# A change to a kernel

A Trainium2 kernel in Tile. Each change is traced through the code before it is run; then its result is given, and at the end why.

## The inputs

From the reference program:

~~~python
kernel_name = 'mk_perceiver_d4_seqx_r4_4fa2cb'
~~~

The reference program's inputs, by name, type and shape:

~~~text
x: float32 [2, 256, 256]
ctx_1024: float32 [2, 4096, 256]
mask_BxS2_ik0: int32 [2, 4096]
L0_xattn_q_w: float32 [256, 256]
L0_xattn_q_b: float32 [256]
L0_xattn_k_w: float32 [256, 256]
L0_xattn_k_b: float32 [256]
L0_xattn_v_w: float32 [256, 256]
L0_xattn_v_b: float32 [256]
L0_attn_w_down_q: float32 [128, 256]
L0_attn_w_down_kv: float32 [128, 256]
L0_attn_w_up_q: float32 [1024, 128]
L0_attn_w_up_k: float32 [1024, 128]
L0_attn_w_up_v: float32 [1024, 128]
L0_attn_w_out: float32 [256, 1024]
L0_attn_ln_scale: float32 [256]
L0_attn_ln_bias: float32 [256]
L0_ffn_w1: float32 [1024, 256]
L0_ffn_conv_w: float32 [1024, 1, 3]
L0_ffn_conv_b: float32 [1024]
L0_ffn_w2: float32 [256, 1024]
L1_xattn_Wq: float32 [256, 256]
L1_xattn_Wk: float32 [256, 256]
L1_xattn_Wv: float32 [256, 256]
L1_xattn_Wo: float32 [256, 256]
L1_attn_Wq: float32 [256, 256]
L1_attn_Wk: float32 [256, 256]
L1_attn_Wv: float32 [256, 256]
L1_attn_Wu: float32 [256, 256]
L1_attn_bu: float32 [256]
L1_ffn_gate_w: float32 [256, 16]
L1_ffn_gate_b: float32 [16]
L1_ffn_shared_wg: float32 [256, 128]
L1_ffn_shared_wu: float32 [256, 128]
L1_ffn_shared_wd: float32 [128, 256]
L1_ffn_experts_wg: float32 [16, 256, 128]
L1_ffn_experts_wu: float32 [16, 256, 128]
L1_ffn_experts_wd: float32 [16, 128, 256]
L2_attn_norm_w: float32 [256]
L2_attn_Wq: float32 [256, 1024]
L2_attn_Wkv: float32 [256, 2048]
L2_attn_Wout: float32 [1024, 256]
L2_attn_Wg: float32 [256, 16]
L2_ffn_W_r: float32 [256, 256]
L2_ffn_W_k: float32 [256, 256]
L2_ffn_W_v: float32 [256, 256]
L2_ffn_mu_r: float32 [256]
L2_ffn_mu_k: float32 [256]
L3_xattn_Wq: float32 [256, 256]
L3_xattn_Wk: float32 [256, 256]
L3_xattn_Wv: float32 [256, 256]
L3_xattn_Wp: float32 [256, 256]
L3_xattn_focusing_factor: float32 []
L3_attn_Wqkv: float32 [256, 768]
L3_attn_bqkv: float32 [768]
L3_attn_Wout: float32 [256, 256]
L3_attn_bout: float32 [256]
L3_ffn_wqkv: float32 [2, 256, 1536]
L3_ffn_q_scale: float32 [2, 64]
L3_ffn_k_scale: float32 [2, 64]
L3_ffn_wo: float32 [2, 512, 256]
L3_ffn_ln_g: float32 [2, 256]
L3_ffn_ln_b: float32 [2, 256]
L3_ffn_w1: float32 [2, 256, 1364]
L3_ffn_b1: float32 [2, 1364]
L3_ffn_w2: float32 [2, 682, 256]
L3_ffn_b2: float32 [2, 256]
~~~

## The kernel

This version passes the check below. Parts that the changes do not touch are left out, as marked.

~~~python
from contextlib import ExitStack, contextmanager, nullcontext
import numpy as np
import concourse.bass as bass
import concourse.tile as tile
from concourse import mybir
from concourse.masks import make_identity
F32 = mybir.dt.float32
BF16 = mybir.dt.bfloat16
I32 = mybir.dt.int32
AF = mybir.ActivationFunctionType
ALU = mybir.AluOpType
AX = mybir.AxisListType
P = 128
NB = 2
S = 256
T = NB * S
NT = T // P
D = 256
ND = D // P
NK = 4096
KC = 512
NKC = NK // KC
H = 16
DH = D // H
HP = 32
NC16 = H * HP // P
NHALF = NC16 // 2
VH = DH + 1
VW = (H - 1) * VH + HP
NG = P // HP
HID = 682
NHC = -(-HID // P)
NEG = -1e30
KEY_OFF = -1e9
MAGIC = 12582912.0
KEEP = 11
# ... lines 37 to 47 stand in the diff
    def banks(self, mm=2, sc=2, acc=2):
        assert mm + 2 * sc + acc <= 8
        with self.tc.tile_pool(name="psum", space=bass.MemoryType.PSUM, reuse_waits="tile") as pool:
            before = self.psum, self.bufs
# ... lines 52 to 62 stand in the diff
        return self.bank("acc", name)
    def sm(self, *shape, dtype=F32, tag=None, name="sm"):
        n = int(np.prod(shape))
        return self.small.tile([P, *shape], dtype, tag=tag or f"sm{n}", name=name)
    def load(self, *names):
        nc = self.nc
        t = self.weights.tile([P, 2048], F32, tag="w", name=f"w_{names[0]}")
        at, parts = 0, []
        for name in names:
            src = self.ins[name]
            n = int(np.prod(src.shape[1:]))
            letters = "abcde"[: len(src.shape) - 1]
            flat = src
            view = t[:, at : at + n]
            if len(letters) > 1:
                flat = src.rearrange(f"p {' '.join(letters)} -> p ({' '.join(letters)})")
                sizes = {c: s for c, s in zip(letters, src.shape[1:])}
                view = view.rearrange(f"p ({' '.join(letters)}) -> p {' '.join(letters)}", **sizes)
            nc.sync.dma_start(out=t[:, at : at + n], in_=flat)
            parts.append(view)
            at += n
        assert at <= 2048, (names, at)
        return parts[0] if len(parts) == 1 else parts
    def vec(self, name, pool=None):
        src = self.ins[name]
        t = (pool or self.const).tile(list(src.shape), F32, name=f"c_{name}", tag=f"c_{name}")
        self.nc.sync.dma_start(out=t, in_=src)
        return t
    def constants(self):
        nc, const = self.nc, self.const
# ... lines 93 to 98 left out
        nc.gpsimd.memset(self.mean_of, 1.0 / D)
        self.eps5 = c([P, 1], "eps5")
        nc.gpsimd.memset(self.eps5, 1e-5)
    def matmuls(self, out, pairs):
        for i, (lhsT, rhs) in enumerate(pairs):
            self.nc.tensor.matmul(out, lhsT=lhsT, rhs=rhs, start=i == 0, stop=i == len(pairs) - 1)
    def copy(self, out, in_):
        self.nc.any.tensor_copy(out, in_)
    def layernorm(self, chunks, name, gamma=None, beta=None, center=True, eps=None):
        nc = self.nc
# ... lines 109 to 127 stand in the diff
                continue
            nc.vector.scalar_tensor_tensor(
                out[:, d, :], chunks[d], gamma[:, d : d + 1], rstd, ALU.mult, ALU.mult
            )
            if beta is not None:
                nc.vector.tensor_scalar_add(out[:, d, :], out[:, d, :], beta[:, d : d + 1])
        return out
    def norm(self, x, name="h"):
        return self.layernorm([x[:, d, :] for d in range(ND)], name)
    def new_x(self, pool=None):
        return (pool or self.stream).tile([P, ND, T], F32, tag="x", name="x", bufs=2)
    def project(self, w, chunks, m):
        ps = self.mm("proj")
        self.matmuls(ps, [(w[:, d, m * P : (m + 1) * P], c) for d, c in enumerate(chunks)])
        return ps
    def add_projection(self, x, w, chunks, bias=None, more=(), pool=None):
        nc = self.nc
        new = self.new_x(pool)
        for m in range(ND):
            ps = self.project(w, chunks, m)
            if bias is None:
                nc.vector.tensor_tensor(new[:, m, :], x[:, m, :], ps, ALU.add)
            else:
                nc.vector.scalar_tensor_tensor(
                    new[:, m, :], ps, bias[:, m : m + 1], x[:, m, :], ALU.add, ALU.add
                )
            for y in more:
                nc.vector.tensor_tensor(new[:, m, :], new[:, m, :], y[:, m, :], ALU.add)
        return new
    def self_attention(self, work, qT, kT, v_of, oT, head_rows, scale, mask=None, causal=False, gates=None):
        nc = self.nc
        per = P // head_rows
        for b in range(NB):
            for c in range(qT.shape[1]):
                o = self.acc("o")
                for i0 in range(0, per, 2):
                    pT = work.tile([P, 2, 2, S], F32, tag="pT", name="pT", bufs=3)
                    for qt in range(2):
# ... lines 166 to 182 left out
                        top = self.sm(2, name="top")
# ... lines 184 to 188 left out
                        for j in range(2):
                            nc.scalar.activation(
# ... lines 191 to 193 left out
                                bias=top[:, j : j + 1],
                                scale=scale,
                                accum_out=r[:, j : j + 1],
# ... lines 197 to 219 left out
                self.copy(oT[:, c, b * S : (b + 1) * S], o[:, :S])
    def values16(self, work, wv, chunks, bias=None):
        nc = self.nc
        v = work.tile([P, NT, H, HP], F32, tag="v16", name="v16", bufs=1)
        nc.gpsimd.memset(v, 0.0)
        for t in range(NT):
            ps = self.mm("v_ps")
            self.matmuls(ps[:, :D], [(c[:, t * P : (t + 1) * P], wv[:, d, :]) for d, c in enumerate(chunks)])
            view = ps[:, :D].rearrange("p (h e) -> p h e", e=DH)
            if bias is None:
                self.copy(v[:, t, :, :DH], view)
# ... lines 231 to 262 stand in the diff
                        nc.vector.tensor_scalar_add(a.qT[:, c, :], ps, q_bias[:, c : c + 1])
                        continue
                    for b in range(NB):
                        at = slice(b * S, (b + 1) * S)
# ... lines 267 to 282 stand in the diff
        NR = NB * NKC
        self.den_row = c([P, P], "den_row")
        for g in range(NG):
            at = g * HP + DH
            nc.vector.tensor_copy(
                self.den_row[:, g * HP : (g + 1) * HP], self.ident[:, at : at + 1].to_broadcast([P, HP])
            )
        self.key_masks = self.tc.dram_tile([2, NR, KC], F32, name="key_masks")
        with self.banks(), self.tc.tile_pool(name="mask", bufs=1) as tmp:
            mi = tmp.tile([NR, KC], I32, name="mask_i", tag="mask_i")
            nc.sync.dma_start(out=mi, in_=self.ins["mask"])
            mf = tmp.tile([NR, KC], F32, name="mask_f", tag="mask_f")
            nc.vector.tensor_copy(mf, mi)
            masks = tmp.tile([NR, 2, KC], F32, name="masks", tag="masks")
            nc.vector.tensor_scalar(masks[:, 0, :], mf, 0.0, KEY_OFF, ALU.is_gt, ALU.mult)
# ... lines 298 to 303 left out
            for b in range(NB):
                for sign, base in ((1, -b * NKC), (-1, b * NKC + NKC - 1)):
                    nc.gpsimd.affine_select(
                        out=rows[:, b, :],
                        in_=rows[:, b, :],
                        pattern=[[0, P]],
                        compare_op=ALU.is_ge,
                        fill=0.0,
                        base=base,
                        channel_multiplier=sign,
# ... lines 314 to 328 left out
    def quantize_tokens(self, work, out, src, rows):
        nc = self.nc
        scale, inverse = self.sm(rows, name="scale"), self.sm(rows, name="inverse")
        nc.vector.tensor_reduce(scale, src, AX.X, ALU.max, apply_absolute_value=True)
# ... lines 333 to 338 left out
    def quantize_weights(self, work, w, n):
        nc = self.nc
        total = self.sm(1, name="w_abs")
        nc.vector.tensor_reduce(total, w, AX.X, ALU.add, apply_absolute_value=True)
        ps = self.mm("w_mean")
        nc.tensor.matmul(ps[:, :1], lhsT=self.ones, rhs=total, start=True, stop=True)
        inverse, scale = self.sm(1, name="w_inv"), self.sm(1, name="w_scale")
# ... lines 346 to 348 left out
        for at in range(0, 2048, 1024):
            part = w[:, at : at + 1024]
            self.quantize(work, part, part, scale, inverse, -1.0, 1.0)
    def to_tokens(self, out, src):
        for t2 in range(0, NT, 2):
            ps = self.mm("tok_ps")
            for t in range(2):
                for d in range(ND):
                    at = (t2 + t) * P
                    self.nc.tensor.transpose(
                        ps[:, (t * ND + d) * P : (t * ND + d + 1) * P], src[:, d, at : at + P], self.ident
                    )
            self.copy(out[:, t2 : t2 + 2, :], ps.rearrange("p (t f) -> p t f", t=2))
    def from_tokens(self, outs, src, n):
        for m in range(0, n, 4):
            k = min(4, n - m)
            ps = self.mm("feat_ps")
            for i in range(k):
                self.nc.tensor.transpose(ps[:, i * P : (i + 1) * P], src[:, (m + i) * P : (m + i + 1) * P], self.ident)
            self.copy(outs(m, k), ps[:, : k * P].rearrange("p (k t) -> p k t", k=k))
# ... lines 369 to 379 stand in the diff
        nc.sync.dma_start(out=ctx, in_=net.ins["ctxT"][b, kc])
        k = self.key_tiles[((2 * b + half) * NKC + kc) % len(self.key_tiles)]
        self.keys[b, half, kc] = k
        rows = k.rearrange("(g r) c n -> g r c n", r=HP)
# ... lines 384 to 390 stand in the diff
            if d == ND - 1:
                if self.k_bias is None:
                    nc.scalar.copy(dense, ps)
                else:
                    nc.scalar.activation(dense, ps, AF.Identity, bias=self.k_bias[:, half : half + 1])
                for i in range(H // 2):
                    g = i % NG * HP
                    nc.sync.dma_start(out=k[g : g + DH, i // NG, :], in_=dense[i * DH : (i + 1) * DH, :])
            yield
        if half:
            return
        v = self.vpool.tile([P, KC // P, VW], F32, name="xv", tag="xv")
        nc.gpsimd.memset(v, 1.0)
# ... lines 404 to 417 stand in the diff
            q0 = b * S + qt * P
            for ci in range(NHALF):
                c = half * NHALF + ci
                for i0 in range(0, NG, 2):
                    sc = self.net.sc("s1")
                    for j in range(2):
                        rows = slice((i0 + j) * HP, (i0 + j + 1) * HP)
                        nc.tensor.matmul(
                            sc[:, j, :], lhsT=self.qT[rows, c, q0 : q0 + P], rhs=k[rows, ci, :], start=True, stop=True
                        )
# ... lines 428 to 433 stand in the diff
        for qt in range(2):
            top = self.tops[qt]
            nc.vector.tensor_reduce(
                top.rearrange("p (h e) -> p h e", e=HP)[:, :, DH], mx[:, qt], AX.X, ALU.max, negate=True
            )
            tp = self.net.mm("top_ps")
            for ci in range(NHALF):
                nc.tensor.transpose(tp[:, ci * P : (ci + 1) * P], top[:, ci * P : (ci + 1) * P], self.net.ident)
# ... lines 442 to 448 stand in the diff
        def scores(ci, t2):
            c = half * NHALF + ci
            pairs = [net.sc("s2") for _ in range(2)]
            for kk in range(2):
                kt = 2 * t2 + kk
                k = self.keys[b, half, kt // (KC // P)]
                at = slice(kt % (KC // P) * P, (kt % (KC // P) + 1) * P)
                for i in range(NG):
                    rows = slice(i * HP, (i + 1) * HP)
                    nc.tensor.matmul(
                        pairs[i // 2][:, i % 2, kk * S : (kk + 1) * S],
                        lhsT=k[rows, ci, at],
                        rhs=self.qT[rows, c, b * S : (b + 1) * S],
                        start=True,
                        stop=True,
                    )
            weights[ci, t2] = []
            for sc in pairs:
                p = self.ppool.tile([P, 2, 2 * S], F32, name="p", tag="p")
                nc.scalar.activation(p, sc, AF.Exp, scale=DH**-0.5)
                weights[ci, t2].append(p)
# ... lines 470 to 475 stand in the diff
                v = self.values[b, kt // (KC // P)]
                for i in range(NG):
                    at = ((half * NHALF + ci) * NG + i) * VH
                    nc.tensor.matmul(
                        self.acc[i * HP : (i + 1) * HP, :S],
                        lhsT=v[:, kt % (KC // P), at : at + HP],
                        rhs=ps[i // 2][:, i % 2, kk * S : (kk + 1) * S],
                        start=kt == 0,
                        stop=kt == NK // P - 1,
# ... lines 485 to 496 stand in the diff
        a = self.ppool.tile([P, S], F32, name="a", tag="a", bufs=2)
# ... lines 498 to 504 stand in the diff
        if self.v_bias is not None:
            nc.vector.tensor_scalar_add(out, out, self.v_bias[:, c : c + 1])
def l0_xattn(net, x):
# ... lines 508 to 516 stand in the diff
    wuq, wuqs = net.load("L0a_wuq", "L0a_wuqs")
    wuk, wuks = net.load("L0a_wuk", "L0a_wuks")
    wout = net.load("L0a_wout")
    g, be = net.vec("L0a_g"), net.vec("L0a_b")
    h0 = net.norm(x)
    h = net.layernorm([h0[:, d, :] for d in range(ND)], "h2", gamma=g, beta=be)
    hc = [h[:, d, :] for d in range(ND)]
    NCH = 8
    with tc.tile_pool(name="l0a", bufs=1) as big, tc.tile_pool(name="l0a_w", bufs=2) as work:
        cos, sin = net.vec("rope_cos", big), net.vec("rope_sin", big)
        lat = []
        for i, w in enumerate((wdq, wdkv)):
            t = big.tile([P, T], F32, name=f"lat{i}", tag=f"lat{i}")
            net.copy(t, net.project(w, hc, 0))
# ... lines 531 to 556 left out
def l0_ffn(net, x):
# ... lines 558 to 560 left out
    NCH = 8
    with tc.tile_pool(name="l0f", bufs=1) as big, tc.tile_pool(name="l0f_w", bufs=2) as work:
# ... lines 563 to 583 left out
        for t in range(NT):
# ... lines 585 to 587 left out
                    sc[:, m // 4, (m % 4) * P : (m % 4 + 1) * P], hid[:, m, t * P : (t + 1) * P], net.ident
                )
            tok = work.tile([P, 1, 1024], F32, tag="tok", name="tok")
            net.copy(tok[:, 0, :], sc.rearrange("p a b -> p (a b)"))
            net.quantize_tokens(work, tok, tok, 1)
            net.from_tokens(lambda m, k: hidq[:, m : m + k, t * P : (t + 1) * P], tok[:, 0, :], NCH)
        return net.add_projection(x, w2, [hidq[:, c, :] for c in range(NCH)])
def l1_xattn(net, x):
# ... lines 596 to 604 stand in the diff
    with tc.tile_pool(name="sa", bufs=1) as big, tc.tile_pool(name="sa_w", bufs=2) as work:
        qk = []
        for n, (w, bias) in enumerate(((wq, qb), (wk, kb))):
            t = big.tile([P, NC16, T], F32, name=f"qk{n}", tag=f"qk{n}")
            for c in range(NC16):
                ps = net.project(w, hc, c)
                if bias is None:
                    net.copy(t[:, c, :], ps)
                else:
                    nc.vector.tensor_scalar_add(t[:, c, :], ps, bias[:, c : c + 1])
            qk.append(t)
        v = net.values16(work, wv, hc, vb)
        oT = big.tile([P, NC16, T], F32, name="oT", tag="oT")
        net.self_attention(work, qk[0], qk[1], lambda t, hd: v[:, t, hd, :], oT, HP, scale, mask=mask)
        return net.add_projection(x, wo, [oT[:, c, :] for c in range(NC16)], bias=ob)
def l1_attn(net, x):
    wq, wk = net.load("L1a_wq", "L1a_wk")
    wv, wo = net.load("L1a_wv", "L1a_wo")
    ob = net.vec("L1a_ob")
    return small_attention(net, x, net.norm(x), wq, wk, wv, wo, 1.0 / 16.0, ob=ob)
def l1_ffn(net, x):
    nc, tc, const = net.nc, net.tc, net.const
    E = 16
# ... lines 628 to 630 left out
    nc.gpsimd.iota(number, pattern=[[1, E]], base=0, channel_multiplier=0, allow_small_or_imprecise_dtypes=True)
    h = net.norm(x)
    hc = [h[:, d, :] for d in range(ND)]
    with tc.tile_pool(name="l1f", bufs=1) as big, tc.tile_pool(name="l1f_w", bufs=2) as work:
# ... lines 635 to 638 left out
        ps = net.mm("gate_ps")
# ... lines 640 to 648 left out
        weight, tops = tile3("weight"), []
        for n in range(2):
            top, first = big.tile([P, NT], F32, name=f"top{n}", tag=f"top{n}"), net.sm(NT, name="first")
# ... lines 652 to 664 left out
        total = net.sm(NT, name="total")
        nc.vector.tensor_tensor(total, tops[0][0], tops[1][0], ALU.add)
        nc.vector.reciprocal(total, total)
        for top, one in tops:
# ... lines 669 to 672 left out
        ps = net.mm("wT_ps")
# ... lines 674 to 678 left out
        accs = [net.acc("moe_acc") for _ in range(ND)]
# ... lines 680 to 706 left out
def l2_xattn(net, x):
# ... lines 708 to 710 left out
    with (
        tc.tile_pool(name="l2x", bufs=1) as big,
        tc.tile_pool(name="l2x_t", bufs=NKC + 2) as cpool,
        tc.tile_pool(name="l2x_n", bufs=3) as npool,
# ... lines 715 to 719 left out
                t = cpool.tile([P, ND, KC], F32, name="ctxT", tag="ctxT")
# ... lines 721 to 769 left out
def l2_attn(net, x):
    nc, tc, const = net.nc, net.tc, net.const
    wq, wk = net.load("L2a_wq"), net.load("L2a_wk")
    wv, wout = net.load("L2a_wv"), net.load("L2a_wout")
    wg = net.vec("L2a_wg")
    nw = net.vec("L2a_nw")
    eps = const.tile([P, 1], F32, name="eps_rms", tag="eps_rms")
# ... lines 777 to 779 left out
    hc = [h[:, d, :] for d in range(ND)]
    NCH = 8
    with tc.tile_pool(name="l2a", bufs=1) as big, tc.tile_pool(name="l2a_w", bufs=2) as work:
# ... lines 783 to 786 left out
        ps = net.mm("gate_ps")
# ... lines 788 to 825 left out
def l2_ffn(net, x):
    nc, tc = net.nc, net.tc
    wr, wk, wv = net.load("L2f_wr", "L2f_wk", "L2f_wv")
# ... lines 829 to 835 left out
    with tc.tile_pool(name="l2f", bufs=1) as big:
        mixed = [big.tile([P, ND, T], F32, name=f"mix{i}", tag=f"mix{i}") for i in range(2)]
        for m in range(ND):
            prev = shifted(net, big, h, m, f"prev{m}")
            for i in range(2):
                t = big.tile([P, T], F32, name="part", tag="part", bufs=2)
                nc.vector.tensor_scalar_mul(t, prev, rest[i][:, m : m + 1])
                nc.vector.scalar_tensor_tensor(
                    mixed[i][:, m, :], h[:, m, :], mu[i][:, m : m + 1], t, ALU.mult, ALU.add
# ... lines 845 to 847 left out
        for m in range(ND):
            ps = net.project(wr, [mixed[0][:, d, :] for d in range(ND)], m)
            nc.scalar.activation(r[:, m, :], ps, AF.Sigmoid)
            ps = net.project(wk, [mixed[1][:, d, :] for d in range(ND)], m)
            nc.scalar.activation(k[:, m, :], ps, AF.Relu)
            nc.vector.tensor_tensor(k[:, m, :], k[:, m, :], k[:, m, :], ALU.mult)
        new = net.new_x()
        for m in range(ND):
            ps = net.project(wv, [k[:, d, :] for d in range(ND)], m)
            nc.vector.tensor_tensor(r[:, m, :], r[:, m, :], ps, ALU.mult)
# ... lines 858 to 879 stand in the diff
        for sign, base in ((1, 0), (-1, DH - 1)):
            nc.gpsimd.affine_select(
                out=sb,
                in_=sb,
                pattern=[[-sign * DH, P // DH], [0, DH]],
                compare_op=ALU.is_ge,
                fill=0.0,
# ... lines 887 to 974 stand in the diff
                den = net.mm("lin_den")
                net.matmuls(den[:, :S], [(km, qT[:, m, at])])
                r = work.tile([P, S], F32, tag="rden", name="rden")
                nc.vector.tensor_scalar_add(r, den[:, :S], 1e-6)
                nc.vector.reciprocal(r, r)
                nc.vector.tensor_tensor(yT[:, m, at], ps[:, :S], r, ALU.mult)
        return net.add_projection(x, wp, [yT[:, d, :] for d in range(ND)])
def keep_if(nc, ap, sign, base, n):
    nc.gpsimd.affine_select(
        out=ap, in_=ap, pattern=[[-sign, n]], compare_op=ALU.is_ge, fill=NEG, base=base, channel_multiplier=sign
    )
def causal_mask(nc, mask, window=None):
    for qt in range(2):
        keep_if(nc, mask[:, qt, :], 1, qt * P, S)
        if window is not None:
            keep_if(nc, mask[:, qt, :], -1, window - qt * P, S)
def l3_attn(net, x):
    nc = net.nc
    wq, wk = net.load("L3a_wq", "L3a_wk")
    wv, wo = net.load("L3a_wv", "L3a_wo")
    qb, kb, vb, ob = (net.vec(f"L3a_{n}b") for n in "qkvo")
    mask = net.const.tile([P, 2, S], F32, name="band", tag="band")
    nc.gpsimd.memset(mask, 0.0)
    for qt in range(2):
# ... lines 999 to 1003 left out
def l3_ffn(net, x):
    nc, tc = net.nc, net.tc
    NH, DHL, NCH = 8, 64, 4
    y = net.norm(x)
    with tc.tile_pool(name="l3f", bufs=1) as big, tc.tile_pool(name="l3f_w", bufs=2) as work:
# ... lines 1009 to 1012 left out
        for layer in range(2):
            n = lambda name: f"L3f{layer}_{name}"
            wq, wk = net.load(n("wq"), n("wk"))
            wv, wo = net.load(n("wv"), n("wo"))
# ... lines 1017 to 1019 left out
            hc = [y[:, 0, :], shifted(net, work, y, 1, "shift_a")]
# ... lines 1021 to 1037 left out
            hc = [h[:, d, :] for d in range(ND)]
# ... lines 1039 to 1067 left out
def rotated(net, work, out, t, ps, scale, table):
    nc = net.nc
    NH, E = 8, 64
    heads = lambda ap: ap.rearrange("p (h e) -> p h e", e=E)
    wide = lambda ap: ap.unsqueeze(1).to_broadcast([P, NH, ap.shape[-1]])
    sq = work.tile([P, NH * E], F32, tag="sq", name="sq")
# ... lines 1074 to 1083 left out
    half = E // 2
    cos, sin = table[:, t % 2, 0, :], table[:, t % 2, 1, :]
    for to, of in ((slice(0, half), slice(half, E)), (slice(half, E), slice(0, half))):
# ... lines 1087 to 1090 left out
BLOCKS = [
# ... lines 1092 to 1094 left out
    l1_xattn,
# ... lines 1096 to 1099 left out
    l2_ffn,
    l3_xattn,
    l3_attn,
    l3_ffn,
]
def perceiver(tc, ins, out):
    with ExitStack() as ctx:
        net = Net(tc, ctx, ins, out)
# ... lines 1108 to 1120 stand in the diff
def head_rows(w):
    out = np.zeros((*w.shape[:-1], H, HP), w.dtype)
    out[..., :DH] = w.reshape(*w.shape[:-1], H, DH)
    return out.reshape(*w.shape[:-1], H * HP)
def per_partition(v):
    return v.reshape(-1, P).T
def head_bias(v, row, value):
    out = np.zeros((H, HP), np.float32)
    if v is not None:
        out[:, :DH] = v.reshape(H, DH)
# ... lines 1131 to 1144 left out
def xpos_tables():
    half = np.arange(0, 64, 2, dtype=np.float32)
# ... lines 1147 to 1150 left out
    base = (half + np.float32(0.4 * 64)) / np.float32(1.4 * 64)
    power = (t - S // 2) / np.float32(64)
    scale = base[None, :] ** power[:, None]
    scale = np.concatenate([scale, scale], -1)
# ... lines 1155 to 1158 left out
def layouts(i):
    a = {}
    a["xT"] = by_rows(i["x"].reshape(T, D).T)
    ctx = i["ctx_1024"]
# ... lines 1163 to 1205 left out
    wq, wk, wv = np.split(i["L3_attn_Wqkv"], 3, -1)
# ... lines 1207 to 1233 left out
    ins = {
        name: nc.dram_tensor(f"in_{name}", a.shape, mybir.dt.from_np(a.dtype), kind="ExternalInput").ap()
        for name, a in arrays.items()
    }
# ... lines 1238 to 1242 left out
~~~

## The check

Each version is built for the chip and then run in the instruction-level simulator with its race detector on. The run must end, and the outputs must be finite and agree with the reference within bounds. A version can fail by a data race, a semaphore race, a deadlock, NaN or inf, wrong values, a read of memory that it has not written, or a refusal by the build. The simulator fills memory that was never written with NaN and refuses most reads of bytes that still belong to an earlier tile. Tile gives a tile its slot at its first write; tiles of one tag take their slots in the order in which the code first writes them, while other ready work may be reordered; a deadlock over slots is found when the kernel is built.

## Change 1, to the kernel above

~~~diff
--- before.py
+++ after.py
@@ -37,11 +37,12 @@
 class Net:
     def __init__(self, tc, ctx, ins, out):
         self.tc, self.nc, self.ins, self.out = tc, tc.nc, ins, out
-        self.psum, self.bufs = None, {}
+        self.psum, self.temp, self.bufs = None, None, {}
+        self.turn, self.acc_in_use = False, False
         pool = lambda name, **k: ctx.enter_context(tc.tile_pool(name=name, **k))
         self.const = pool("const", bufs=1)
         self.stream = pool("stream", bufs=2)
-        self.weights = pool("weights", bufs=4)
+        self.weights = pool("weights", bufs=3)
         self.small = pool("small", bufs=6)
         self.constants()
     @contextmanager
@@ -52,11 +53,18 @@
             self.psum, self.bufs = pool, dict(mm=mm, sc=sc, acc=acc)
             yield
             self.psum, self.bufs = before
+    @contextmanager
+    def stage(self):
+        with self.banks(), self.tc.tile_pool(name="temp", bufs=2, reuse_waits="tile") as self.temp:
+            yield
     def bank(self, tag, name):
         shape = [P, 2, 512] if tag == "sc" else [P, 512]
         return self.psum.tile(shape, F32, tag=tag, name=name, bufs=self.bufs[tag])
     def mm(self, name="mm"):
-        return self.bank("mm" if self.bufs["mm"] else "acc", name)
+        return self.bank("mm", name)
+    def spare(self, name):
+        self.turn = not self.turn and not self.acc_in_use
+        return self.bank("acc" if self.turn else "mm", name)
     def sc(self, name="sc"):
         return self.bank("sc", name)
     def acc(self, name="acc"):
@@ -109,19 +117,19 @@
         if center:
             mean = self.mm("mean")
             self.matmuls(mean, [(self.mean_of, x) for x in chunks])
-            xc = self.stream.tile([P, ND, T], F32, tag="xc", name="xc", bufs=1)
+            xc = self.temp.tile([P, ND, T], F32, tag="xc", name="xc", bufs=1)
             for d in range(ND):
                 nc.vector.tensor_tensor(xc[:, d, :], chunks[d], mean, ALU.subtract)
             chunks = [xc[:, d, :] for d in range(ND)]
-        sq = self.stream.tile([P, ND, T], F32, tag="sq", name="sq", bufs=1)
+        sq = self.temp.tile([P, ND, T], F32, tag="sq", name="sq", bufs=1)
         for d in range(ND):
             nc.scalar.activation(sq[:, d, :], chunks[d], AF.Square)
         var = self.mm("var")
         self.matmuls(var, [(self.mean_of, sq[:, d, :]) for d in range(ND)])
-        rstd = self.stream.tile([P, T], F32, tag="rstd", name="rstd")
+        rstd = self.temp.tile([P, T], F32, tag="rstd", name="rstd")
         nc.scalar.activation(rstd, var, AF.Sqrt, bias=self.eps5 if eps is None else eps)
         nc.vector.reciprocal(rstd, rstd)
-        out = self.stream.tile([P, ND, T], F32, tag=name, name=name, bufs=1)
+        out = self.temp.tile([P, ND, T], F32, tag=name, name=name, bufs=1)
         for d in range(ND):
             if gamma is None:
                 nc.vector.tensor_tensor(out[:, d, :], chunks[d], rstd, ALU.mult)
@@ -231,32 +239,22 @@
             else:
                 nc.vector.tensor_tensor(v[:, t, :, :DH], view, bias.rearrange("p (h e) -> p h e", e=DH), ALU.add)
         return v
-    def context_attention(self, x, h, q_bias, k_bias, v_bias, wq, wk, wv, wo, layer, alive=None):
+    def context_attention(self, x, q_bias, k_bias, v_bias, wq, wk, wv, wo, layer, alive=None):
         nc, tc = self.nc, self.tc
         with (
-            self.banks(mm=0, sc=3, acc=2),
+            tc.manual_schedule(engines={mybir.EngineType.PE}),
             tc.tile_pool(name="xa", bufs=1) as big,
             tc.tile_pool(name="xa_ctx", bufs=2) as cpool,
-            tc.tile_pool(name="xa_v", bufs=NKC + 2) as vpool,
-            tc.tile_pool(name="xa_p", bufs=4) as ppool,
         ):
-            a = ContextAttention(self, layer, cpool, vpool, ppool)
-            a.qT = big.tile([P, NC16, T], F32, name="xa_qT", tag="qT")
-            a.aT = big.tile([P, NC16, T], F32, name="xa_aT", tag="aT")
+            a = ContextAttention(self, layer, big, cpool)
             a.wk, a.wv, a.k_bias, a.v_bias = wk, wv, k_bias, v_bias
-            for i in range(2):
-                t = big.tile([P, NHALF * P], F32, name=f"xa_top{i}", tag=f"top{i}")
-                nc.gpsimd.memset(t, 0.0)
-                a.tops.append(t)
-            for i in range(NKC + 2):
-                t = big.tile([P, NHALF, KC], F32, name=f"xa_k{i}", tag=f"k{i}")
-                nc.gpsimd.memset(t, 1.0)
-                a.key_tiles.append(t)
             units = [(b, half) for b in range(NB) for half in range(2)]
             chunks = iter([a.project_keys(*u, kc) for u in units for kc in range(NKC)])
-            with tc.manual_schedule(engines={mybir.EngineType.PE}):
-                for _ in range(2):
-                    run(next(chunks))
+            with self.stage():
+                begun = [next(chunks) for _ in range(2)]
+                for chunk in begun:
+                    run(chunk, ND)
+                h = self.norm(x)
                 for c in range(NC16):
                     ps = self.project(wq, [h[:, d, :] for d in range(ND)], c)
                     if alive is None:
@@ -267,16 +265,29 @@
                         nc.vector.tensor_scalar(
                             a.qT[:, c, at], ps[:, at], q_bias[:, c : c + 1], alive[:, b : b + 1], ALU.add, ALU.mult
                         )
-                for b, half in units:
+            with (
+                self.banks(mm=1, sc=3, acc=1),
+                tc.tile_pool(name="xa_v", bufs=NKC + 1) as vpool,
+                tc.tile_pool(name="xa_p", bufs=4) as ppool,
+                tc.tile_pool(name="focus", bufs=3) as fpool,
+            ):
+                a.vpool, a.ppool = vpool, ppool
+                for chunk in begun:
+                    run(chunk)
+                focused = self.focus.take_in(layer, fpool)
+                for (b, half), n_in in zip(units, (2, 3, 1, 2)):
                     mx = self.small.tile([P, 2, H // 2, NKC], F32, tag="mx", name="mx", bufs=2)
+                    aside = self.focus.project(n_in)
                     for kc in range(NKC):
-                        more = next(chunks, iter(())) if kc + 1 < NKC else iter(())
-                        a.first_scores(b, half, kc, mx, more)
-                    more = next(chunks, iter(()))
-                    run(more, ND)
+                        more = next(chunks, iter(())) if kc + 2 <= NKC else iter(())
+                        a.first_scores(b, half, kc, mx, more, aside, n_in)
+                    run(aside)
                     a.shift_queries(b, half, mx)
-                    a.weigh(b, half, more)
-            return self.add_projection(x, wo, [a.aT[:, c, :] for c in range(NC16)])
+                    a.weigh(b, half, chunks, focused)
+                run(focused)
+                self.focus.add_up()
+            with self.stage():
+                return self.add_projection(x, wo, [a.aT[:, c, :] for c in range(NC16)])
     def context_constants(self):
         nc, const = self.nc, self.const
         c = lambda shape, name, dtype=F32: const.tile(shape, dtype, name=name, tag=name)
@@ -369,11 +380,125 @@
 def run(steps, n=None):
     for _ in steps if n is None else zip(range(n), steps):
         pass
+FOCUS_STEPS = DH + 1
+class Focus:
+    def __init__(self, net):
+        self.net, self.nc = net, net.nc
+        const, nc = net.const, net.nc
+        src = net.ins["L3x_wkv"]
+        self.wkv = const.tile(list(src.shape), F32, name="wkv", tag="wkv")
+        nc.sync.dma_start(out=self.wkv, in_=src)
+        self.power = net.vec("L3x_ff")
+        self.eps = const.tile([P, 1], F32, name="eps6", tag="eps6")
+        nc.gpsimd.memset(self.eps, 1e-6)
+        self.rank0 = const.tile([P, DH], BF16, name="rank0", tag="rank0")
+        nc.gpsimd.iota(
+            self.rank0, pattern=[[-1, DH]], base=DH - 1, channel_multiplier=0, allow_small_or_imprecise_dtypes=True
+        )
+        self.kv = [const.tile([P, ND, P + 1], F32, name=f"kv{b}", tag=f"kv{b}") for b in range(NB)]
+    def magnitudes(self, y, total, t, ps):
+        self.nc.scalar.activation(y[:, t, :], ps, AF.Prelu, alpha=-0.01, accum_out=total[:, t : t + 1])
+    def weigh(self, y, total):
+        nc = self.nc
+        top, norm = (self.net.sm(NT, name=n) for n in ("f_top", "f_norm"))
+        nc.scalar.activation(y, y, AF.Ln, bias=self.eps)
+        nc.gpsimd.tensor_scalar(y, y, self.power[:, 0:1], 1.0, ALU.mult, ALU.mult)
+        nc.vector.tensor_reduce(top, y, AX.X, ALU.max, negate=True)
+        for t in range(NT):
+            nc.scalar.activation(
+                y[:, t, :], y[:, t, :], AF.Exp, bias=top[:, t : t + 1], accum_out=norm[:, t : t + 1]
+            )
+        factor = self.net.sm(NT, name="f_factor", tag="f_factor")
+        nc.vector.tensor_scalar(factor, total, 1.0 / D, 1e-6, ALU.mult, ALU.add)
+        nc.vector.reciprocal(norm, norm)
+        nc.vector.tensor_tensor(factor, factor, norm, ALU.mult)
+        return factor
+    def sparsify(self, pool, y, factor):
+        nc = self.nc
+        NH = NT * H
+        w = y.rearrange("p t (h e) -> p (t h) e", e=DH)
+        rank = pool.tile([P, NH, DH], BF16, tag="rank", name="rank", bufs=1)
+        nc.vector.tensor_copy(rank, self.rank0.unsqueeze(1).to_broadcast([P, NH, DH]))
+        yield
+        for s in range(1, DH):
+            n = DH - s
+            ge = pool.tile([P, NH, DH], BF16, tag="ge", name="ge", bufs=2)
+            nc.vector.tensor_tensor(ge[:, :, :n], w[:, :, :n], w[:, :, s:], ALU.is_ge)
+            nc.vector.tensor_tensor(rank[:, :, s:], rank[:, :, s:], ge[:, :, :n], ALU.add)
+            nc.vector.tensor_tensor(rank[:, :, :n], rank[:, :, :n], ge[:, :, :n], ALU.subtract)
+            yield
+        flat = y.rearrange("p t d -> p (t d)")
+        nc.vector.scalar_tensor_tensor(
+            flat, rank.rearrange("p h e -> p (h e)"), float(KEEP), flat, ALU.is_lt, ALU.mult
+        )
+        for t in range(NT):
+            nc.vector.tensor_scalar_mul(y[:, t, :], y[:, t, :], factor[:, t : t + 1])
+        yield
+    def take_in(self, b, pool):
+        self.b, self.pool, self.waiting, self.done, self.n_in = b, pool, [], None, 0
+        return self.steps(pool)
+    def steps(self, pool):
+        for kc in range(NKC):
+            y, factor, v = self.waiting.pop(0)
+            steps = self.sparsify(pool, y, factor)
+            for n, _ in enumerate(steps):
+                if n == DH // 2:
+                    self.add_up()
+                elif n == FOCUS_STEPS - 1:
+                    self.done = kc, y, v
+                yield
+    def add_up(self):
+        if not self.done:
+            return
+        (kc, k, v), self.done = self.done, None
+        nc = self.nc
+        ps = self.net.spare("kv_sum")[:, : ND * (P + 1)].rearrange("p (m e) -> p m e", m=ND)
+        for m in range(ND):
+            for t in range(NT):
+                nc.tensor.matmul(
+                    ps[:, m, :], lhsT=k[:, t, m * P : (m + 1) * P], rhs=v[:, t, m, :], start=t == 0, stop=t == NT - 1
+                )
+        kv = self.kv[self.b]
+        if kc == 0:
+            nc.vector.tensor_copy(kv, ps)
+        else:
+            nc.vector.tensor_tensor(kv, kv, ps, ALU.add)
+    def project(self, n):
+        net, nc = self.net, self.nc
+        self.add_up()
+        for kc in range(self.n_in, self.n_in + n):
+            ctx = self.pool.tile([P, ND, KC], F32, name="f_ctx", tag="f_ctx", bufs=1)
+            nc.sync.dma_start(out=ctx, in_=net.ins["ctxT"][self.b, kc])
+            y = self.pool.tile([P, NT, D], F32, name="fy", tag="fy")
+            v = self.pool.tile([P, NT, ND, P + 1], F32, name="fv", tag="fv")
+            nc.gpsimd.memset(v[:, :, :, P : P + 1], 1.0)
+            total = net.sm(NT, name="f_total", tag="f_total")
+            for t in range(NT):
+                ps = net.spare("kv_ps")
+                for d in range(ND):
+                    at = slice(t * P, (t + 1) * P)
+                    nc.tensor.matmul(ps, lhsT=ctx[:, d, at], rhs=self.wkv[:, d, :], start=d == 0, stop=d == ND - 1)
+                    if d == ND - 1:
+                        self.magnitudes(y, total, t, ps[:, :D])
+                        nc.scalar.copy(v[:, t, :, :P], ps[:, D:].rearrange("p (m e) -> p m e", m=ND))
+                    if d == ND - 1 and t == NT - 1:
+                        self.waiting.append((y, self.weigh(y, total), v))
+                    yield
+        self.n_in += n
 class ContextAttention:
-    def __init__(self, net, layer, cpool, vpool, ppool):
-        self.net, self.nc, self.layer = net, net.nc, layer
-        self.cpool, self.vpool, self.ppool = cpool, vpool, ppool
+    def __init__(self, net, layer, big, cpool):
+        self.net, self.nc, self.layer, self.cpool = net, net.nc, layer, cpool
+        self.qT = big.tile([P, NC16, T], F32, name="xa_qT", tag="qT")
+        self.aT = big.tile([P, NC16, T], F32, name="xa_aT", tag="aT")
         self.tops, self.key_tiles, self.keys, self.values = [], [], {}, {}
+        for i in range(2):
+            t = big.tile([P, NHALF * P], F32, name=f"xa_top{i}", tag=f"top{i}")
+            self.nc.gpsimd.memset(t, 0.0)
+            self.tops.append(t)
+        for i in range(NKC + 1):
+            t = big.tile([P, NHALF, KC], F32, name=f"xa_k{i}", tag=f"k{i}")
+            self.nc.gpsimd.memset(t, 1.0)
+            self.key_tiles.append(t)
     def project_keys(self, b, half, kc):
         net, nc = self.net, self.nc
         ctx = self.cpool.tile([P, ND, KC], F32, name="ctxT", tag="ctxT")
@@ -384,7 +509,7 @@
         mask = net.key_masks[self.layer, b * NKC + kc]
         nc.sync.dma_start(out=rows[:, DH + 1], in_=mask.unsqueeze(0).unsqueeze(0).to_broadcast([NG, NHALF, KC]))
         dense = self.cpool.tile([P, KC], F32, name="k_dense", tag="k_dense")
-        ps = net.mm("k_ps")
+        ps = net.spare("k_ps")
         for d in range(ND):
             at = slice(half * P, (half + 1) * P)
             nc.tensor.matmul(ps, lhsT=self.wk[:, d, at], rhs=ctx[:, d, :], start=d == 0, stop=d == ND - 1)
@@ -404,14 +529,14 @@
         self.values[b, kc] = v
         heads = v[:, :, : H * VH].rearrange("p k (h e) -> p k h e", e=VH)
         for k2 in range(0, KC // P, 2):
-            ps = net.mm("v_ps")
+            ps = net.spare("v_ps")
             for kk in range(2):
                 at = slice((k2 + kk) * P, (k2 + kk + 1) * P)
                 net.matmuls(ps[:, kk * D : (kk + 1) * D], [(ctx[:, d, at], self.wv[:, d, :]) for d in range(ND)])
                 if kk == 1:
                     nc.scalar.copy(heads[:, k2 : k2 + 2, :, :DH], ps.rearrange("p (k h e) -> p k h e", k=2, e=DH))
                 yield
-    def first_scores(self, b, half, kc, mx, more):
+    def first_scores(self, b, half, kc, mx, more, aside, n_in):
         nc = self.nc
         k = self.keys[b, half, kc]
         for qt in range(2):
@@ -428,6 +553,9 @@
                     h0 = ci * NG + i0
                     nc.vector.tensor_reduce(mx[:, qt, h0 : h0 + 2, kc], sc, AX.X, ALU.max)
                 run(more, 1 if half or (qt + ci) % 2 else 2)
+                step = (kc - 1) * 2 * NHALF + qt * NHALF + ci
+                pieces = lambda n: max(n, 0) * n_in * NT * ND // ((NKC - 1) * 2 * NHALF)
+                run(aside, pieces(step + 1) - pieces(step))
         run(more)
     def shift_queries(self, b, half, mx):
         nc = self.nc
@@ -442,7 +570,7 @@
             q0 = b * S + qt * P
             q = self.qT[:, half * NHALF : (half + 1) * NHALF, q0 : q0 + P]
             nc.vector.tensor_tensor(q, q, tp[:, : NHALF * P].rearrange("p (c q) -> p c q", c=NHALF), ALU.add)
-    def weigh(self, b, half, more):
+    def weigh(self, b, half, chunks, focused):
         net, nc = self.net, self.nc
         steps = [(ci, t2) for ci in range(NHALF) for t2 in range(NK // P // 2)]
         weights = {}
@@ -470,6 +598,7 @@
         def values(ci, t2):
             if t2 == 0:
                 self.acc = net.acc("attn_acc")
+                net.acc_in_use = True
             ps = weights.pop((ci, t2))
             for kk in range(2):
                 kt = 2 * t2 + kk
@@ -485,12 +614,17 @@
                     )
             if 2 * t2 + 2 == NK // P:
                 self.normalize(b, half * NHALF + ci)
+        more = iter(())
         for n, step in enumerate(steps):
             scores(*step)
             if n:
                 values(*steps[n - 1])
-            next(more, None)
+            if n == len(steps) // 2 + NKC // 2:
+                more = next(chunks, iter(()))
+            run(more, 1)
+            run(focused, 2 * FOCUS_STEPS * (n + 1) // len(steps) - 2 * FOCUS_STEPS * n // len(steps))
         values(*steps[-1])
+        net.acc_in_use = False
         run(more)
     def normalize(self, b, c):
         net, nc = self.net, self.nc
@@ -498,7 +632,7 @@
         nc.vector.tensor_copy(a, self.acc[:, :S])
         den = net.mm("den")
         nc.tensor.matmul(den[:, :S], lhsT=net.den_row, rhs=a, start=True, stop=True)
-        r = self.ppool.tile([P, S], F32, name="rden", tag="rden", bufs=2)
+        r = self.ppool.tile([P, S], F32, name="rden", tag="rden", bufs=1)
         nc.vector.reciprocal(r, den[:, :S])
         out = self.aT[:, c, b * S : (b + 1) * S]
         nc.vector.tensor_tensor(out, a, r, ALU.mult)
@@ -508,9 +642,7 @@
     wq, wk = net.load("L0x_wq", "L0x_wk")
     wv, wo = net.load("L0x_wv", "L0x_wo")
     qb, kb, vb = net.vec("L0x_qb"), net.vec("L0x_kb"), net.vec("L0x_vb")
-    with net.banks():
-        h = net.norm(x)
-    return net.context_attention(x, h, qb, kb, vb, wq, wk, wv, wo, 0)
+    return net.context_attention(x, qb, kb, vb, wq, wk, wv, wo, 0)
 def l0_attn(net, x):
     nc, tc = net.nc, net.tc
     wdq, wdkv, wuv = net.load("L0a_wdq", "L0a_wdkv", "L0a_wuv")
@@ -596,9 +728,7 @@
     wq, wk = net.load("L1x_wq", "L1x_wk")
     wv, wo = net.load("L1x_wv", "L1x_wo")
     qb = net.vec("row17")
-    with net.banks():
-        h = net.norm(x)
-    return net.context_attention(x, h, qb, None, None, wq, wk, wv, wo, 1, net.alive)
+    return net.context_attention(x, qb, None, None, wq, wk, wv, wo, 1, net.alive)
 def small_attention(net, x, h, wq, wk, wv, wo, scale, qb=None, kb=None, vb=None, ob=None, mask=None):
     nc, tc = net.nc, net.tc
     hc = [h[:, d, :] for d in range(ND)]
@@ -858,22 +988,11 @@
             nc.vector.tensor_tensor(new[:, m, :], r[:, m, :], x[:, m, :], ALU.add)
         return new
 def l3_xattn(net, x):
-    nc, tc, const = net.nc, net.tc, net.const
-    wkv = net.load("L3x_wkv")
+    nc, tc, focus = net.nc, net.tc, net.focus
     wq, wp = net.load("L3x_wq", "L3x_wp")
-    power = net.vec("L3x_ff")
-    eps = const.tile([P, 1], F32, name="eps6", tag="eps6")
-    nc.gpsimd.memset(eps, 1e-6)
-    NH = NT * H
-    rank0 = const.tile([P, DH], BF16, name="rank0", tag="rank0")
-    nc.gpsimd.iota(rank0, pattern=[[-1, DH]], base=DH - 1, channel_multiplier=0, allow_small_or_imprecise_dtypes=True)
     h = net.norm(x)
     hc = [h[:, d, :] for d in range(ND)]
-    with (
-        tc.tile_pool(name="l3x", bufs=1) as big,
-        tc.tile_pool(name="l3x_c", bufs=3) as cpool,
-        tc.tile_pool(name="l3x_w", bufs=2) as work,
-    ):
+    with tc.tile_pool(name="l3x", bufs=1) as big, tc.tile_pool(name="l3x_w", bufs=2) as work:
         same = big.tile([P, P], F32, name="same", tag="same")
         sb = same.rearrange("p (h e) -> p h e", e=DH)
         nc.gpsimd.memset(same, 1.0 / NK)
@@ -887,88 +1006,25 @@
                 base=base,
                 channel_multiplier=sign,
             )
-        def focus(views):
-            y = work.tile([P, NT, D], F32, tag="fy", name="fy")
-            z = work.tile([P, NT, D], F32, tag="fz", name="fz")
-            for g, view in enumerate(views):
-                at = slice(2 * g, 2 * g + 2)
-                nc.scalar.activation(z[:, at, :], view, AF.Identity, bias=eps, scale=-0.01)
-                nc.vector.scalar_tensor_tensor(y[:, at, :], view, 1e-6, z[:, at, :], ALU.add, ALU.max)
-            total, top, norm = (net.sm(NT, name=n) for n in ("f_total", "f_top", "f_norm"))
-            nc.vector.tensor_reduce(total, y, AX.X, ALU.add)
-            nc.scalar.activation(z, y, AF.Ln)
-            nc.vector.tensor_scalar_mul(z, z, power[:, 0:1])
-            nc.vector.tensor_reduce(top, z, AX.X, ALU.max, negate=True)
-            for t in range(NT):
-                nc.scalar.activation(
-                    y[:, t, :], z[:, t, :], AF.Exp, bias=top[:, t : t + 1], accum_out=norm[:, t : t + 1]
-                )
-            nc.vector.reciprocal(norm, norm)
-            nc.vector.tensor_tensor(norm, norm, total, ALU.mult)
-            for t in range(NT):
-                nc.vector.tensor_scalar(y[:, t, :], y[:, t, :], norm[:, t : t + 1], 1.0 / D, ALU.mult, ALU.mult)
-            w = y.rearrange("p t (h e) -> p (t h) e", e=DH)
-            rank = work.tile([P, NH, DH], BF16, tag="rank", name="rank")
-            nc.vector.tensor_copy(rank, rank0.unsqueeze(1).to_broadcast([P, NH, DH]))
-            for s in range(1, DH):
-                n = DH - s
-                ge = work.tile([P, NH, DH], BF16, tag="ge", name="ge")
-                nc.vector.tensor_tensor(ge[:, :, :n], w[:, :, :n], w[:, :, s:], ALU.is_ge)
-                nc.vector.tensor_tensor(rank[:, :, s:], rank[:, :, s:], ge[:, :, :n], ALU.add)
-                nc.vector.tensor_tensor(rank[:, :, :n], rank[:, :, :n], ge[:, :, :n], ALU.subtract)
-            out = work.tile([P, NT, D], F32, tag="fout", name="fout")
-            nc.vector.scalar_tensor_tensor(
-                out.rearrange("p t d -> p (t d)"),
-                rank.rearrange("p h e -> p (h e)"),
-                float(KEEP),
-                y.rearrange("p t d -> p (t d)"),
-                ALU.is_lt,
-                ALU.mult,
-            )
-            return out
+        q = big.tile([P, NT, D], F32, name="q", tag="q")
+        total = net.sm(NT, name="f_total", tag="f_total")
+        for t in range(NT):
+            at = slice(t * P, (t + 1) * P)
+            ps = net.mm("q_ps")
+            net.matmuls(ps[:, :D], [(c[:, at], wq[:, d, :]) for d, c in enumerate(hc)])
+            focus.magnitudes(q, total, t, ps[:, :D])
+        run(focus.sparsify(work, q, focus.weigh(q, total)))
         qT = big.tile([P, ND, T], F32, name="qT", tag="qT")
-        views = []
-        for g in range(2):
-            sc = net.sc("q_ps")
-            for t in range(2):
-                at = slice((2 * g + t) * P, (2 * g + t + 1) * P)
-                net.matmuls(sc[:, t, :D], [(c[:, at], wq[:, d, :]) for d, c in enumerate(hc)])
-            views.append(sc[:, :, :D])
-        q = focus(views)
         for t in range(NT):
             net.from_tokens(lambda m, k: qT[:, m : m + k, t * P : (t + 1) * P], q[:, t, :], ND)
         yT = big.tile([P, ND, T], F32, name="yT", tag="yT")
         for b in range(NB):
-            accs = [net.acc("kv_acc") for _ in range(ND)]
-            for kc in range(NKC):
-                c = cpool.tile([P, ND, KC], F32, name="ctxT", tag="ctxT")
-                nc.sync.dma_start(out=c, in_=net.ins["ctxT"][b, kc])
-                v = work.tile([P, NT, ND, P + 1], F32, tag="v", name="v")
-                nc.gpsimd.memset(v[:, :, :, P : P + 1], 1.0)
-                views = []
-                for g in range(2):
-                    sc = net.sc("kv_ps")
-                    for t in range(2):
-                        at = slice((2 * g + t) * P, (2 * g + t + 1) * P)
-                        net.matmuls(sc[:, t, :], [(c[:, d, at], wkv[:, d, :]) for d in range(ND)])
-                    for t in range(2):
-                        nc.scalar.copy(v[:, 2 * g + t, :, :P], sc[:, t, D:].rearrange("p (m e) -> p m e", m=ND))
-                    views.append(sc[:, :, :D])
-                k = focus(views)
-                for t in range(NT):
-                    for m in range(ND):
-                        nc.tensor.matmul(
-                            accs[m][:, : P + 1],
-                            lhsT=k[:, t, m * P : (m + 1) * P],
-                            rhs=v[:, t, m, :],
-                            start=kc == 0 and t == 0,
-                            stop=kc == NKC - 1 and t == NT - 1,
-                        )
             for m in range(ND):
                 kv = work.tile([P, P], F32, tag="kv", name="kv")
                 km = work.tile([P, P], F32, tag="km", name="km")
-                nc.vector.scalar_tensor_tensor(kv, same, NK / S, accs[m][:, :P], ALU.mult, ALU.mult)
-                nc.vector.tensor_scalar_mul(km, same, accs[m][:, P : P + 1])
+                of = focus.kv[b][:, m, :]
+                nc.vector.scalar_tensor_tensor(kv, same, NK / S, of[:, :P], ALU.mult, ALU.mult)
+                nc.vector.tensor_scalar_mul(km, same, of[:, P : P + 1])
                 at = slice(b * S, (b + 1) * S)
                 ps = net.mm("lin_ps")
                 net.matmuls(ps[:, :S], [(kv, qT[:, m, at])])
@@ -1108,13 +1164,14 @@
         x = net.new_x()
         net.nc.sync.dma_start(out=x, in_=ins["xT"])
         net.context_constants()
+        net.focus = Focus(net)
         for block in BLOCKS:
-            with nullcontext() if block in (l0_xattn, l1_xattn) else net.banks():
+            with nullcontext() if block in (l0_xattn, l1_xattn) else net.stage():
                 x = block(net, x)
-        y = net.stream.tile([P, NT, D], F32, tag="xc", name="y", bufs=1)
-        with net.banks():
+        with net.stage():
+            y = net.temp.tile([P, NT, D], F32, tag="y", name="y", bufs=1)
             net.to_tokens(y, x)
-        net.nc.sync.dma_start(out=out.rearrange("(t p) d -> p t d", p=P), in_=y)
+            net.nc.sync.dma_start(out=out.rearrange("(t p) d -> p t d", p=P), in_=y)
 def by_rows(w):
     k, m = w.shape
     return w.reshape(k // P, P, m).transpose(1, 0, 2)
~~~

### Trace

1. Hunks in order.
 - `Net.__init__`: `weights` goes from 4 to 3 slots; new flags `turn`, `acc_in_use`.
 - `stage()`: banks plus a `temp` pool. `mm()` is always tag `mm`; the new `spare()` alternates tags `acc` and `mm`.
 - `layernorm`: scratch and output move from `stream` to `temp`.
 - `context_attention`: the PE manual schedule now wraps everything. Projections run in `stage()`, attention in `banks(mm=1, sc=3, acc=1)`. Value slots and key tiles become NKC+1. New pool `focus` with `bufs=3`.
 - New class `Focus`: constants, `fy`, `fv`, `f_ctx`, `rank`, `ge`, sums `kv[b]`, PSUM `kv_ps`, `kv_sum`.
 - `ContextAttention`: tiles built in its constructor; `k_ps`, `v_ps` come from `spare`.
 - `first_scores`: also runs `aside`. `weigh`: pulls one chunk at a middle step and runs `focused`; `rden` has one slot.
 - `l0_xattn`, `l1_xattn`: norm moves inside. `l3_xattn`: uses `focus.kv`. `perceiver`: `stage()` per block, output inside it.

2. Constants: D=256, H=16, DH=16, HP=32, NC16=4, NHALF=2, NT=4, ND=2, NKC=8. PSUM in the attention part is 1 + 2·3 + 1 = 8 banks, which the assertion accepts.

3. Do the eight focus chunks balance? `(2, 3, 1, 2)` sums to 8. `sparsify` yields 1 + 15 + 1 = 17 = FOCUS_STEPS, and `weigh` has 2·16 = 32 steps that consume 34 focus steps, two chunks per unit. Waiting counts after each projection are 2, 3, 2, 2, so `pop(0)` always finds an entry. Unit 1 needs three `fy` slots; `project` begins with `self.add_up()`, which releases the last old one first. The counts hold.

4. Is `kv[b]` written before it is read? Layer 0 fills `kv[0]` and layer 1 `kv[1]`; `if kc == 0:` copies, later chunks add, and the final `self.focus.add_up()` takes the eighth. `l3_xattn` reads both later. Each `ps[:, m, :]` group finishes before the other starts in that bank, so the second start flag, which by the Trainium skill's PSUM page clears bits and not data, loses nothing. 2·129 fp32 fits a bank.

5. Operands: `nc.gpsimd.tensor_scalar` works on `y` in SBUF. ScalarE reads PSUM with `Prelu` and alpha -0.01, giving max(x, -0.01x); the 1e-6 is put back by the Ln bias and in `factor`. No PSUM operand reaches GpSimd.

6. Can the single `mm` and `acc` slots be held by a tile that stays open across a yield? `project` does `ps = net.spare("kv_ps")`, a matmul for d=0, `yield`, then d=1 with the readers. So after an odd number of pieces a `kv_ps` is open. `project_keys` leaves `k_ps` open between its first two yields, and `v_ps` between kk=0 and kk=1. `spare` alternates while `acc_in_use` is False, so allocation i and i+2 share one slot. An open tile tolerates exactly one later allocation.

7. Unit 0 (half 0), order inside a trip: `run(more, 1 if half or (qt + ci) % 2 else 2)`, then `run(aside, ...)`. For (qt,ci) = (0,0),(0,1),(1,0),(1,1), `more` advances 2,1,1,2: k d0 and d1; v0 kk=0; v0 kk=1; v1 both. `pieces(n)` = 16n//28 = 4n//7.
 First trips, kc=1: steps 0 to 3 give cumulative 0,1,1,2. `v0` is allocated at step 1, then `kv_ps` on the other tag; `v0` closes at step 2; `v1` at step 3 takes v0's freed tag; `kv_ps` closes. This works.
 Steps 5, 8 and 12 also open a `kv_ps`: step 5 closes at 6 with no new allocation between; step 8 sees only `v0` at step 9, closing at step 10; step 12 sees only `v0` at 13. These work as well.

8. Middle trip: step 15 is kc=4, (1,1). pieces(15)=60//7=8, pieces(16)=64//7=9: a `kv_ps` opens on some tag A. pieces(17)=68//7=9: step 16 runs no aside piece. pieces(18)=72//7=10: it closes only in step 17.
 Step 16 is kc=5, (0,0): `more` (the chunk for kc=7 of unit 0) allocates `k_ps`, tag B, and completes it. Step 17, (0,1): `run(more, 1)` comes first and allocates `v_ps`, tag A, with matmuls for kk=0. Only then does `run(aside, 1)` issue the d=1 matmul of the open `kv_ps`.
 Tag A has one slot. The `v_ps` matmul therefore waits for the release of `kv_ps`, which needs its d=1 matmul and the two ScalarE reads. That matmul is later in the PE order, held by `tc.manual_schedule(engines={mybir.EngineType.PE})`. It is a cycle.

9. Does some line let d=1 go first? `acc_in_use` is False in unit 0's `first_scores`, so alternation is as computed; other PSUM tiles in that span are tag `sc` and do not flip `turn`. `run` uses `zip(range(n), steps)`, range first, so no extra piece is consumed. Nothing closes the suspicion.

10. Independent second place, `weigh` of unit 1. Chunks taken: 2 begun, 7 in unit 0's loop (`kc + 2 <= NKC`), 1 in its weigh, 7 in unit 1's loop, so its weigh takes index 17: unit 2, half 0, with values. It starts at n = 16 + 4 = 20: k d0 at 20, d1 at 21, v0 at 22 and 23, v1 kk=0 at 24. Focus steps reach 34·25//32 = 26 at n=24 (25 before), and step 26 is n=8 of the second chunk, where `add_up` finds `done` set. With `acc_in_use` True both `v_ps` and `kv_sum` are on `mm`, one slot, and `v_ps` closes only at n=25. The same cycle arises.

11. Remaining: `rden` with one slot only serialises normalisations. `weights` with 3 slots faces four loads in `l0_attn` and `l2_attn`; the fourth DMA waits for an earlier tile's readers, and outside the manual PE order other ready work may pass it. NKC+1 key tiles: at kc=6 unit 0 writes tile 8, so none of its eight is overwritten; chunk 9 reuses tile 0 in `weigh` at n=20, after ci=1 scores for kt 8 on, and chunk kc=0 of ci=1 was read at n=16 to 17. That closes.

12. Weighing: both findings follow from fixed program order and slot counts, independent of timing, and the first is met in unit 0 of layer 0 while slots are assigned. The forecast is a deadlock over the `acc`/`mm` slots, found by the build. The remaining doubt is whether the PE manual order is strict in the left-out builder.

Verdict before the run: it deadlocks (chance of passing: 13 in 100).

### Result

The version deadlocked.

~~~text
DeadlockException: Deadlock detected!
Tile fv_1945 (needed by I-1946, InstMemset from kernel.py::474) is waiting for a slot of tag 'fv' (without tag= or offset=, a tile's tag is its name) of pool 'focus' (bufs=3); all of that tag's slots are held by fv_1802, fv_388, fv_638.
Tile w_L0a_wuq_5883 (needed by I-5884, InstDMACopy from kernel.py::89) is waiting for a slot of tag 'w' of pool 'weights' (bufs=3); all of that tag's slots are held by w_L0a_wdq_5879, w_L0x_wq_127, w_L0x_wv_130.
Tile xv_2841 (needed by I-2842, InstMemset from kernel.py::528) is waiting for a slot of tag 'xv' (without tag= or offset=, a tile's tag is its name) of pool 'xa_v' (bufs=9); all of that tag's slots are held by xv_2136, xv_257, xv_271, xv_318, xv_380, xv_453, xv_522, xv_589, xv_675.
Tile f_ctx_1799 (needed by I-1800, InstDMACopy from kernel.py::471) is waiting for a slot of tag 'f_ctx' (without tag= or offset=, a tile's tag is its name) of pool 'focus' (bufs=1); all of that tag's slots are held by f_ctx_635.
Tile ctxT_1371 (needed by I-1372, InstDMACopy from kernel.py::505) is waiting for a slot of tag 'ctxT' (without tag= or offset=, a tile's tag is its name) of pool 'xa_ctx' (bufs=2); all of that tag's slots are held by ctxT_651, ctxT_718.
Tile v_ps_677 (needed by I-678, InstMatmult from kernel.py::112) is waiting for a slot of tag 'mm' of pool 'psum' (bufs=1); all of that tag's slots are held by kv_ps_641.
Tile rank_2242 (needed by I-2243, InstTensorCopy from kernel.py::421) is waiting for a slot of tag 'rank' (without tag= or offset=, a tile's tag is its name) of pool 'focus' (bufs=1); all of that tag's slots are held by rank_1268.
If the tiles on a line above must be live at the same time, raise bufs= for their tag or give some of them another tag.
  line 1296, in kernel: with tile.TileContext(nc) as tc:
~~~

## Trying a fix

Step 8 found it: `v_ps_677` waits for the one `mm` slot, which `kv_ps_641` holds across a yield. The other lines follow from the halted order. Step 10's `v_ps` against `kv_sum` is the same slip. Each tile must finish between yields.

~~~diff
--- before.py
+++ after.py
@@ -484,5 +484,5 @@
                     if d == ND - 1 and t == NT - 1:
                         self.waiting.append((y, self.weigh(y, total), v))
-                    yield
+                yield
         self.n_in += n
 class ContextAttention:
@@ -536,5 +536,5 @@
                 if kk == 1:
                     nc.scalar.copy(heads[:, k2 : k2 + 2, :, :DH], ps.rearrange("p (k h e) -> p k h e", k=2, e=DH))
-                yield
+            yield
     def first_scores(self, b, half, kc, mx, more, aside, n_in):
         nc = self.nc
@@ -555,5 +555,5 @@
                 run(more, 1 if half or (qt + ci) % 2 else 2)
                 step = (kc - 1) * 2 * NHALF + qt * NHALF + ci
-                pieces = lambda n: max(n, 0) * n_in * NT * ND // ((NKC - 1) * 2 * NHALF)
+                pieces = lambda n: max(n, 0) * n_in * NT // ((NKC - 1) * 2 * NHALF)
                 run(aside, pieces(step + 1) - pieces(step))
         run(more)
~~~

No `kv_ps` or `v_ps` stays open across a yield. An open `k_ps` meets at most one `kv_ps`, on the other tag. In `weigh` it closes at n=21, before `kv_sum` at n=24. The first aside piece, which may allocate both `kv_sum` and `kv_ps`, comes at steps 2, 6 and 3 of units 1 to 3, with nothing open. Buffers do not grow. The doubt is a fault this one hid, in SBUF space or later blocks. Chance of passing: 77 in 100.

The patched version stopped with an error in the simulator.

~~~text
NotImplementedError: the simulator doesn't model ACTIVATE function Prelu
~~~

### A second try, on top of the first

The first try's cause and patch hold: the build found no deadlock, so the slot fault is gone and one that it hid shows. `Focus.magnitudes` issues `AF.Prelu`, a function the change brought in, and the simulator does not model it. Step 5 took that line as good for its value only. The replaced `focus` used `AF.Identity` with `scale=-0.01` and a maximum. A repair has to give `max(x, -0.01x)` in `y` and its row sum in `total`, since `self.eps` in the Ln and the 1e-6 in `factor` put the rest back. VectorE may take one tensor input from PSUM, so ScalarE first writes -0.01x to SBUF; VectorE then takes the maximum with `ps` and sums the row. This one method serves `kv_ps` and `q_ps`, and no other printed line names Prelu.

~~~diff
--- before.py
+++ after.py
@@ -398,5 +398,8 @@
         self.kv = [const.tile([P, ND, P + 1], F32, name=f"kv{b}", tag=f"kv{b}") for b in range(NB)]
     def magnitudes(self, y, total, t, ps):
-        self.nc.scalar.activation(y[:, t, :], ps, AF.Prelu, alpha=-0.01, accum_out=total[:, t : t + 1])
+        nc = self.nc
+        nc.scalar.activation(y[:, t, :], ps, AF.Identity, scale=-0.01)
+        nc.vector.tensor_tensor(y[:, t, :], y[:, t, :], ps, ALU.max)
+        nc.vector.tensor_reduce(total[:, t : t + 1], y[:, t, :], AX.X, ALU.add)
     def weigh(self, y, total):
         nc = self.nc
~~~

Identity, `ALU.max` and `ALU.add` all stood in the old `focus`, so the simulator should know them. Only `ps` is in PSUM in the maximum. No new tile is needed, and slots are first written in the same order; `kv_ps` gains one more reader, issued before the yield. What remains is a fault never yet reached: the GpSimd `tensor_scalar`, the biased Ln, or a value in `kv[b]`. Chance of passing: 83 in 100.

The patched version passed the check.

The build and run confirm both patches together; the patched version was not run on a chip. Closing `kv_ps` and `v_ps` between yields cures the slot fault without undoing the overlap, but interleaves more coarsely. `magnitudes` gives up one fused ScalarE pass for one ScalarE and two VectorE instructions. Neither yield hunk was tested alone. `k_ps` still crosses a yield, safe only by its counts, and could be closed likewise; so the first try's "Each tile must finish between yields" asks more than the slots need. The second patch works around a function that the simulator lacks; it mends no fault shown for a chip.

## Why change 1 failed

The rule comes from the code and the message: with one slot, a tile left open over a yield must get its last write, and so its reads, before the next first write of its tag on the same ordered engine. Earlier, `v_ps` drew on two `acc` slots and no `aside` ran. Second rule, from the first try's run: the simulator refuses a function it does not model, whatever its formula.

On a chip. The build stops while the instructions are being ordered, so no program exists and nothing reaches a chip.

The trace in hindsight. Step 8 decided it: the piece counts 8, 9, 9, 10 and the two tags recount, and the message names that pair. The result settles step 12's doubt whether the PE order is strict.

Step 10's second cycle recounts too, but the message does not name that pair, so the result does not test it. In the patched version the chunk begun at n=20 makes its `v_ps` tiles whole at n=22 and n=23, before focus step 26 calls `add_up` at n=24.

Step 5 traced the value of `Prelu` but not whether the simulator has it. That fault showed once the deadlock was gone; it is a limit of the check and says nothing of the chip.

Step 11's worry about `weights`, three slots against four loads, is no root: the patched version keeps three slots and passes.

To carry over. When generators are interleaved on a manually ordered engine and share single-slot tags by alternation, list which tile is open at each yield and count the allocations until it closes, through a step in which one generator gets no piece.
